# A change to a kernel

A Trainium2 kernel in raw Bass. Each change is traced through the code before it is run; then its result is given, and at the end why.

## The inputs

From the reference program:

~~~python
kernel_name = 'mk_adj_resnorm_d2_adj_r2_5c8205'
~~~

The reference program's inputs, by name, type and shape:

~~~text
x: float32 [2048, 256]
adj: int32 [2048, 2048]
nodemask: int32 [2048]
L0_gnn_h_target: float32 [2048, 256]
L0_gnn_ln1_scale: float32 [256]
L0_gnn_ln1_bias: float32 [256]
L0_gnn_Wq: float32 [256, 256]
L0_gnn_bq: float32 [256]
L0_gnn_Wk: float32 [256, 256]
L0_gnn_bk: float32 [256]
L0_gnn_Wv: float32 [256, 256]
L0_gnn_bv: float32 [256]
L0_gnn_Wo: float32 [256, 256]
L0_gnn_bo: float32 [256]
L0_gnn_ln2_scale: float32 [256]
L0_gnn_ln2_bias: float32 [256]
L0_gnn_W1: float32 [256, 1024]
L0_gnn_W2: float32 [1024, 256]
L1_gnn_W_w: float32 [256, 256]
L1_gnn_W_b: float32 [256]
L1_gnn_a: float32 [64, 1]
~~~

## The kernel

This version passes the check below. Parts that the changes do not touch are left out, as marked.

~~~python
import concourse.bass as bass
from concourse import mybir
from contextlib import ExitStack
P = 128
N = 2048
D = 256
H = 8
HD = D // H
NT = N // P
NC = D // P
# ... lines 11 to 16 stand in the diff
NEG = -1e30
EMPTY = -1e29
SLOPE = 0.2
AR = 4
def build(nc, ln1_sc, ln1_bc, bqc_d, Wbc, x, h_target, adj_s, nodemask, ln1_s, ln1_b, Wq, Wk, bk, Wv, bv, Wo, bo,
          ln2_s, ln2_b, W1, W2, Ww, WwT, Wb, att_a, out):
    f32, bf16, i32 = mybir.dt.float32, mybir.dt.bfloat16, mybir.dt.int32
    ALU, ACT, AX = mybir.AluOpType, mybir.ActivationFunctionType, mybir.AxisListType
    ds = bass.ds
    with ExitStack() as ctx:
        def sb(name, shape, dt=f32):
            return ctx.enter_context(nc.sbuf_tensor(name, shape, dt))
# ... lines 29 to 32 left out
        xs = sb("xs", [P, NT, D])
        ht = sb("ht", [P, NT, D])
        krows = sb("krows", [P, NT, D])
        vrows = sb("vrows", [P, NT, H * VW])
        qT = sb("qT", [P, NT, NC, P])
        macc = sb("macc", [P, NT, H])
        vmean = sb("vmean", [P, D])
        k_dram = [nc.dram_tensor(f"k_dram{l}", (N, D), f32).ap() for l in range(2)]
        v_dram = [nc.dram_tensor(f"v_dram{l}", (N, H * VW), f32).ap() for l in range(2)]
# ... lines 42 to 45 left out
        w2 = sb("w2", [P, NF, D])
        wwT = sb("wwT", [P, NC, D + NS])
        ww = sb("ww", [P, NC, D])
        ablk = sb("ablk", [P, NC, NS])
# ... lines 50 to 54 left out
        s2bc = sb("s2bc", [P, D])
        b2bc = sb("b2bc", [P, D])
        bh = sb("bh", [P, D + NS])
# ... lines 58 to 62 left out
        tm = sb("tm", [P, NT])
        identf = sb("identf", [P, P])
# ... lines 65 to 68 left out
        before = sb("before", [P, P], bf16)
        nhalf = sb("nhalf", [P, 2 * NT])
# ... lines 71 to 82 left out
        mv = sb("mv", [P, 2 * NT, 2])
        mv4 = sb("mv4", [P, 4, 2])
        ve = sb("ve", [P, 2 * NT])
        rstd = sb("rstd", [P, 2 * NT])
# ... lines 87 to 104 left out
        done = sb("done", [NT, NU + 2])
# ... lines 106 to 114 left out
        Oacc = sb("Oacc", [P, NT, H * VW])
# ... lines 116 to 120 left out
        Vg = [sb(f"Vg{r}", [P, H * VW]) for r in range(2)]
        Mg = [sb(f"Mg{r}", [P, P], i32) for r in range(2)]
        Mb = [sb(f"Mb{r}", [P, P], bf16) for r in range(2)]
        qz = [sb(f"qz{r}", [P, H, P]) for r in range(2)]
        KTs = [sb(f"KTs{r}", [P, D]) for r in range(2)]
        Z = [sb(f"Z{r}", [P, H * P]) for r in range(2)]
        Y = sb("Y", [P, H * P])
        Pr = [sb(f"Pr{r}", [P, H * P]) for r in range(2)]
        PTs = [sb(f"PTs{r}", [P, H * P]) for r in range(2)]
        mu = sb("mu", [P, H])
        mnew = sb("mnew", [P, H])
        dm = [sb(f"dm{r}", [P, H]) for r in range(2)]
# ... lines 133 to 144 stand in the diff
        x1s = sb("x1s", [P, 2, D])
        x1T = sb("x1T", [P, 2, NC, P])
        qrow = sb("qrow", [P, 2, D])
        ctx.close()
        ctx = whole
        pS = [pb(f"pS{r}", [P, H * P]) for r in range(2)]
        pPT = pb("pPT", [P, H * P])
        pKT = pb("pKT", [P, 512])
        pO = pb("pO", [P, 512])
# ... lines 154 to 157 left out
        ve_ready, rstd_ready = sem("ve_ready"), sem("rstd_ready")
# ... lines 159 to 162 left out
        kv_stored = [sem("kv_stored0"), sem("kv_stored1")]
# ... lines 164 to 168 left out
        carrier = sem("carrier")
        out_done = sem("out_done")
        S = []
        for l in range(2):
            S.append({n: sem(f"{n}_{l}") for n in (
                "k_got0", "k_got1", "v_got0", "v_got1", "m_got0", "m_got1", "q_got0", "q_got1",
                "listed", "vlisted", "mask_ready", "kt_ready", "kt_done", "s_ready", "s_free",
# ... lines 176 to 184 stand in the diff
            e.drain().then_inc(phase, 1)
            e.wait_ge(phase, 5 * k)
        def wait_alone(e, semaphore, value):
            e.wait_ge(semaphore, value)
            e.sem_inc(carrier, 1)
        def heads(ap, w):
# ... lines 191 to 196 stand in the diff
            np_ = sp.value_load(npair[0:1, 0:1], min_val=1, max_val=NU // 2)
            def bring(u, r):
                j = sp.value_load(utile[0:1, ds(u + 1, 1)], min_val=0, max_val=NT - 1)
                sp.wait_ge(s["s_ready"], u + 1)
                for a in range(4):
                    rows = slice(HD * a, HD * a + HD)
                    sp.dma_start(qz[r][rows, a:H:4, :],
                                 qT[rows, ds(j, 1), :, :].rearrange("p o c t -> p (o c) t")
                                 ).then_inc(s[f"q_got{r}"], 16)
            sp.wait_ge(s["q_clear"], 1)
            bring(0, 0)
            bring(1, 1)
            with sp.Fori(0, np_) as p:
                bring(p * 2 + 2, 0)
                bring(p * 2 + 3, 1)
            for r in range(2):
                wait_alone(sp, s[f"q_got{r}"], (np_ + 1) * 64)
        @block.sync
        def _(sp):
            sp.dma_start(xs[:, :, :], x.rearrange("(p a) d -> p a d", a=NT)).then_inc(ld_x, 16)
            sp.dma_start(ht[:, :, :], h_target.rearrange("(p a) d -> p a d", a=NT)).then_inc(ld_h, 16)
            adj_v = adj_s.rearrange("(p i j) a -> p i (j a)", i=NT, j=NT)
            for r in range(AR):
                sp.dma_start(adjb[r][:, :], adj_v[:, r, :]).then_inc(adj_ld[r], 16)
            with sp.Fori(1, NT // AR) as it:
                for r in range(AR):
                    sp.wait_ge(adj_used, it * AR + (r + 1 - AR))
                    sp.dma_start(adjb[r][:, :], adj_v[:, ds(it * AR + r, 1), :].rearrange(
                        "p i n -> p (i n)")).then_inc(adj_ld[r], 16)
# ... lines 226 to 240 stand in the diff
            def sources(u, r):
                c = g.value_load(ucol[0:1, ds(u, 1)], min_val=0, max_val=NU)
                wait_alone(g, s["mask_ready"], u + 1)
                wait_alone(g, s["kt_ready"], u + 1)
                g.tensor_copy(urow[r][:, 0:1], srow[:, ds(c, 1)])
                g.tensor_copy(uinv[r][:, :], invalid[:, ds(c, 1)])
                g.tensor_copy(urow[r][:, 1:2], mrow[:, ds(c, 1)]).then_inc(s["listed"], 1)
# ... lines 248 to 251 left out
                g.indirect_dma_start(Kg[r][:, :], None, k_dram[l],
                                     bass.IndirectOffsetOnAxis(ap=urow[r][:, 0:1], axis=0)
                                     ).then_inc(s[f"k_got{r}"], 16)
            def source_values(u, r):
# ... lines 256 to 259 left out
                g.indirect_dma_start(Vg[r][:, :], None, v_dram[l],
# ... lines 261 to 268 left out
            with g.Fori(0, np_) as p:
# ... lines 270 to 279 left out
        def _(g):
            g.memset(identf[:, :], 0.0)
# ... lines 282 to 284 left out
            g.memset(nhalf[:, :], -0.5)
            g.memset(ablk[:, :, :], 0.0)
            g.memset(vrows[:, :, :], 1.0)
# ... lines 288 to 298 left out
            g.affine_select(out=identf[:, :], in_=identf[:, :], compare_op=ALU.not_equal, fill=1.0,
# ... lines 300 to 303 left out
            g.wait_ge(ve_ready, 1)
            g.tensor_tensor(rstd[:, :], ve[:, :], nhalf[:, :], ALU.pow).then_inc(rstd_ready, 1)
            g.wait_ge(ld_small, SMALL)
            g.drain().then_inc(ht_done, 2)
            g.tensor_tensor(bobc[:, :], bobc[:, :], b1bc[:, :], ALU.add)
            g.drain()
            with g.Fori(0, NT // AR) as it:
                for k in range(AR):
                    j = it * AR + k
                    row = ht[:, ds(j, 1), :].rearrange("p o d -> p (o d)")
                    g.wait_ge(xn_ready, j + 1)
                    g.tensor_tensor(row, xn[k % 2][:, 1, :], s1bc[:, :], ALU.mult)
                    g.drain().then_inc(ht_done, 1)
                    g.tensor_tensor(row, row, bobc[:, :], ALU.add)
                wait_alone(g, kv_done, it * AR + (AR + 2))
                store_rows(g, 0, it * AR, AR)
            g.wait_ge(kv_stored[0], 32 * NT // AR)
            meet(g, 1)
            pool_attention(g, 0)
            meet(g, 2)
            g.memset(krows[:, :, :], 0.0)
            g.memset(qrow[:, :, :], 0.0)
            g.drain()
            g.memset(krows[:, :, 0:D:HD], 1.0)
# ... lines 328 to 344 stand in the diff
            m = M[1]
            with g.Fori(0, NT // 2) as it:
                g.wait_ge(m["ve_ready"], it + 1)
                g.tensor_tensor(rstd[:, 0:2], ve[:, 0:2], nhalf[:, 0:2], ALU.pow
                                ).then_inc(m["rstd_ready"], 1)
                wait_alone(g, m["out_ready"], it + 1)
                g.dma_start(out.rearrange("(p a) d -> p a d", a=NT)[:, ds(it * 2, 2), :],
                            ht[:, ds(it * 2, 2), :]).then_inc(out_done, 16)
        def bcast(ap):
            return ap.partition_broadcast(P)
        def act_attention(act, l):
# ... lines 356 to 361 left out
            def keys(u, r):
                act.wait_ge(s["kt_ready"], u + 3)
                act.wait_ge(s["s_ready"], u + 1)
                act.activation(KTs[r][:, :], pKT[:, 0:D], ACT.Copy).then_inc(s["kt_done"], 1)
            def slope(u):
                act.wait_ge(s["s_ready"], u + 3)
                act.wait_ge(s["s_free"], u + 2)
                act.activation(Y[:, :], pS_of(u)[:, :], ACT.Copy, scale=SLOPE).then_inc(s["y_ready"], 1)
# ... lines 370 to 374 left out
            def transposed(u, r):
                act.wait_ge(s["pt_ready"], u + 3)
                act.wait_ge(s["pv_done"], u + 1)
                act.activation(PTs[r][:, :], pPT[:, :], ACT.Copy).then_inc(s["pt_done"], 1)
            def pS_of(u):
                return pS[0] if u is None else pS[parity[0]]
# ... lines 381 to 385 left out
            with act.Fori(0, np_) as p:
# ... lines 387 to 395 left out
        def _(act):
            def small(dst, src):
                act.dma_start(dst, src).then_inc(ld_small, 16)
            for c in range(NC):
                rows = slice(P * c, P * c + P)
                act.dma_start(wkv[:, c, 0:D], Wk[rows, :]).then_inc(ld_w, 16)
                act.dma_start(wkv[:, c, D:2 * D], Wv[rows, :]).then_inc(ld_w, 16)
                act.dma_start(wq[:, c, :], Wq[rows, :]).then_inc(ld_w, 16)
# ... lines 404 to 413 left out
            for q in range(4):
                small(acol[HD * q:HD * (q + 1), :], att_a)
            small(bh[:, 0:D], bcast(Wb))
# ... lines 417 to 420 left out
            act.dma_start(wwT[:, :, 0:D], WwT.rearrange("(c p) n -> p c n", p=P)).then_inc(ld_late, 16)
            act.dma_start(s2bc[:, :], bcast(ln2_s)).then_inc(ld_late, 16)
            act.dma_start(b2bc[:, :], bcast(ln2_b)).then_inc(ld_late, 16)
# ... lines 424 to 426 left out
            with act.Fori(0, NT // 2) as it:
                def scale(j, r):
                    act.wait_ge(tx_ready, j + 1)
                    act.wait_ge(hT_used, j + 1)
                    for i in range(2):
                        for c in range(NC):
                            last = act.activation(
                                hT[r][:, i, c, :], pS[r][:, (2 * i + c) * P:(2 * i + c + 1) * P],
                                ACT.Identity, bias=b1c[:, c:c + 1], scale=s1c[:, c:c + 1])
                    last.then_inc(hT_ready, 1)
                def queries(j, r):
                    act.wait_ge(qp_ready, j + 1)
                    for c in range(NC):
                        last = act.activation(
                            qT[:, ds(j, 1), c, :].rearrange("p o t -> p (o t)"),
                            (pKT, pO)[r][:, c * P:(c + 1) * P],
                            ACT.Identity, bias=bqc[:, c:c + 1], scale=float(HD) ** -0.5)
                    last.then_inc(q_done, 1)
                for r in range(2):
                    scale(it * 2 + r, r)
                for r in range(2):
                    queries(it * 2 + r, r)
            meet(act, 1)
# ... lines 450 to 473 stand in the diff
            m = M[1]
            with act.Fori(0, NT // 2) as it:
                act.wait_ge(m["neg_ready"], it + 1)
                act.activation(tmpr[:, :, :], tmpr[:, :, :], ACT.Exp).then_inc(m["exp_ready"], 1)
        def vector_attention(v, l):
            s = S[l]
            np_ = v.value_load(npair[0:1, 0:1], min_val=1, max_val=NU // 2)
            v.memset(macc[:, :, :], NEG)
            v.memset(Oacc[:, :, :], 0.0)
            v.memset(ea[1][:, :], 1.0)
            v.memset(pO[:, 0:H * VW], 0.0)
# ... lines 485 to 492 left out
            def running_maximum(j, scores):
                old = macc[:, ds(j, 1), :].rearrange("p o h -> p (o h)")
                v.tensor_reduce(mu[:, :], heads(scores, P), AX.X, ALU.max)
# ... lines 496 to 499 left out
            def softmax(u, r):
                j = v.value_load(utile[0:1, ds(u + 1, 1)], min_val=0, max_val=NT - 1)
                scores = pS[r][:, :]
                if l == 0:
                    v.wait_ge(s["s_ready"], u + 3)
                else:
                    v.wait_ge(s["y_ready"], u + 1)
# ... lines 507 to 512 left out
                v.tensor_tensor(dm[r][:, :], old, mnew[:, :], ALU.subtract)
                v.tensor_tensor(heads(Z[r][:, :], P), heads(scores, P),
                                mnew[:, :].unsqueeze(2).broadcast_to([P, H, P]), ALU.subtract
# ... lines 516 to 518 left out
            def merge(u, r):
                j = v.value_load(utile[0:1, ds(u + 1, 1)], min_val=0, max_val=NT - 1)
                mine = Oacc[:, ds(j, 1), :].rearrange("p o w -> p (o w)")
                v.wait_ge(s["ea_done"], u + 2)
                v.tensor_tensor(heads(mine, VW), heads(mine, VW),
                                ea[r][:, :].unsqueeze(2).broadcast_to([P, H, VW]), ALU.mult)
                v.drain()
                v.wait_ge(s["pv_done"], u + 3)
                v.tensor_tensor(mine, mine, pO[:, 0:H * VW], ALU.add).then_inc(s["merged"], 1)
            half_of = [0]
            mask(0, 0)
            with v.Fori(0, np_) as p:
                half_of[0] = p
                mask(p * 2 + 1, 1)
                softmax(p * 2, 0)
                merge(p * 2 - 1, 1)
                half_of[0] = p + 1
                mask(p * 2 + 2, 0)
                softmax(p * 2 + 1, 1)
# ... lines 538 to 560 stand in the diff
        def statistics(v, rows, ready):
            v.drain()
            for k in range(2):
                v.bn_stats(stats[:, k, :], rows[:, k, :])
            v.drain()
            for k in range(2):
                v.bn_aggr(mv[:, k, :], stats[:, k, :])
            v.drain()
# ... lines 569 to 621 stand in the diff
                v.tensor_scalar(tmpr[:, :, :], ctxr[:, :, :], 0.0, None, ALU.min
                                ).then_inc(m["neg_ready"], 1)
                v.scalar_tensor_tensor(y[:, :, :].rearrange("p k d -> p (k d)"),
                                       ctxr[:, :, :].rearrange("p k d -> p (k d)"), 0.0,
                                       xs[:, ds(j0, 2), :].rearrange("p k d -> p (k d)"),
                                       ALU.max, ALU.add)
                v.drain()
                v.wait_ge(m["exp_ready"], it + 1)
                v.scalar_tensor_tensor(y[:, :, :].rearrange("p k d -> p (k d)"),
                                       tmpr[:, :, :].rearrange("p k d -> p (k d)"), -1.0,
                                       y[:, :, :].rearrange("p k d -> p (k d)"), ALU.add, ALU.add)
                statistics(v, y, m["ve_ready"])
                v.wait_ge(m["rstd_ready"], it + 1)
                for k in range(2):
                    v.tensor_scalar(ht[:, ds(j0 + k, 1), :].rearrange("p o d -> p (o d)"), y[:, k, :],
                                    mv[:, k, 0:1], rstd[:, k:k + 1], ALU.subtract, ALU.mult)
                v.drain().then_inc(m["out_ready"], 1)
        @block.vector
        def _(v):
            v.wait_ge(ld_x, 16)
            v.wait_ge(ld_h, 16)
            with v.Fori(0, NT // 2) as it:
                for k in range(2):
                    for i, src in enumerate((xs, ht)):
                        v.bn_stats(stats[:, 2 * k + i, :],
                                   src[:, ds(it * 2 + k, 1), :].rearrange("p o d -> p (o d)"))
# ... lines 648 to 651 left out
                v.tensor_copy(mv[:, ds(it * 4, 4), :], mv4[:, :, :])
            v.drain()
            v.tensor_scalar(ve[:, :], mv[:, :, 1], EPS, None, ALU.add).then_inc(ve_ready, 1)
            v.wait_ge(ld_small, SMALL)
            v.tensor_scalar(tm[:, :], nmi[:, :], 1.0, None, ALU.is_equal)
            v.tensor_scalar(bqc[:, :], bqc[:, :], float(HD) ** -0.5, None, ALU.mult)
            v.wait_ge(consts, 1)
            v.tensor_copy(identb[:, :], identf[:, :])
            v.tensor_scalar(negi[:, :, :], identf[:, :].unsqueeze(1).broadcast_to([P, 4, P]), NEG,
                            None, ALU.mult)
            for c in range(NC):
                for q in range(4):
                    rows = slice(HD * q, HD * q + HD)
                    for i in range(2):
                        h = i * H + 4 * c + q
                        v.tensor_copy(ablk[rows, c, h:h + 1], acol[rows, i:i + 1])
            v.tensor_copy(bhm[:, :, :], bhc[:, :].unsqueeze(2).broadcast_to([P, NC, P]))
            v.drain().then_inc(dconsts, 1)
            v.drain().then_inc(kv_done, 2)
            v.wait_ge(rstd_ready, 1)
            with v.Fori(0, NT // AR) as it:
                def normalise(j, r):
                    v.wait_ge(xn_used, j + 1)
                    v.wait_ge(ht_done, j + 1)
                    for i, src in enumerate((xs, ht)):
                        last = v.tensor_scalar(
                            xn[r][:, i, :], src[:, ds(j, 1), :].rearrange("p o d -> p (o d)"),
                            mv[:, ds(j * 2 + i, 1), 0:1].rearrange("p o d -> p (o d)"),
                            rstd[:, ds(j * 2 + i, 1)], ALU.subtract, ALU.mult)
# ... lines 681 to 686 left out
                def keys_values(j, r):
                    v.wait_ge(kvp_ready, j + 1)
                    kvp = pPT[:, 512 * r:512 * r + 512]
                    v.scalar_tensor_tensor(krows[:, ds(j, 1), :].rearrange("p o d -> p (o d)"),
                                           kvp[:, 0:D], tm[:, ds(j, 1)], bkv[:, 0:D],
                                           ALU.mult, ALU.add)
                    v.scalar_tensor_tensor(values(vrows[:, ds(j, 1), :].rearrange("p o d -> p (o d)")),
                                           heads(kvp[:, D:2 * D], HD), tm[:, ds(j, 1)],
                                           heads(bkv[:, D:2 * D], HD),
                                           ALU.mult, ALU.add).then_inc(kv_done, 1)
                for half in range(AR // 2):
                    pair = [(it * AR + (2 * half + r), r) for r in range(2)]
                    for j, r in pair:
                        normalise(j, r)
                    for j, r in pair:
                        edges(j, 2 * half + r)
# ... lines 703 to 707 left out
            v.scalar_tensor_tensor(place[:, :], pS[0][:, 512:512 + NU], 1.0, any16[:, :],
                                   ALU.add, ALU.mult)
            v.drain()
            v.tensor_scalar(placei[:, :], place[:, :], float(P - 1), None, ALU.add)
# ... lines 712 to 718 left out
            v.tensor_tensor(pay[:, :, 1, :], hif[:, :].unsqueeze(2).broadcast_to([P, NU, NT]),
                            iob[:, :].unsqueeze(1).broadcast_to([P, NU, NT]), ALU.is_equal)
            v.drain()
            v.tensor_scalar(pay[:, :, 0, :], pay[:, :, 1, :], pvals[:, 0:1], None, ALU.mult)
            v.drain()
            v.tensor_tensor(pay[:, :, 1, :], pay[:, :, 1, :],
                            ioh[:, :].unsqueeze(2).broadcast_to([P, NU, NT]), ALU.mult)
            v.drain().then_inc(pay_ready, 1)
            with v.Fori(0, NT // 2) as it:
# ... lines 728 to 749 left out
            v.scalar_tensor_tensor(mrow[:, 1:], srcf[:, :], float(NT), ioh[:, :], ALU.mult, ALU.add)
            v.tensor_scalar(nbf[:, :], pS[1][:, 512:512 + NT], float(P - 1), None, ALU.add)
# ... lines 752 to 759 left out
            v.tensor_tensor_scan(incl[:, :], tmp16[:, 0, :], nbf[:, :], 0.0, ALU.mult, ALU.add)
            v.drain()
            v.tensor_tensor(tmp16[:, 0, :], incl[:, :], identf[:, 0:NT], ALU.mult)
            v.tensor_tensor(tmp16[:, 1, :], nbf[:, :], identf[:, 0:NT], ALU.mult)
            v.drain()
            v.tensor_reduce(inclq[:, 0:2], tmp16[:, :, :], AX.X, ALU.add)
            v.memset(inclq[:, 2:3], 1.0)
            v.drain()
            v.tensor_scalar(done[:, :], iou[0:NT, :], inclq[0:NT, 0:1], None, ALU.is_ge
                            ).then_inc(done_ready, 1)
            v.wait_ge(rows_ready, 1)
            tile_of, units_before = pKT[0:1, 0:NU + 2], pO[0:1, 0:NU + 2]
            v.scalar_tensor_tensor(t0[:, :], tile_of, float(NT), iou[0:1, :], ALU.mult, ALU.add)
            v.tensor_scalar(t1[:, :], iou[0:1, :], incl[0:1, NT - 1:NT], None, ALU.is_lt)
            v.tensor_scalar(t2[:, :], tile_of, float(NT - 1), None, ALU.min)
            v.drain()
            v.scalar_tensor_tensor(t0[:, :], t0[:, :], 1.0, units_before, ALU.add, ALU.subtract)
            v.memset(utile[:, 0:1], 0)
            v.tensor_copy(utile[:, 1:], t2[:, :])
            v.tensor_scalar(t3[:, :], incl[0:1, NT - 1:NT], 1.0, None, ALU.add)
            v.drain()
            v.tensor_tensor(ucol[:, :], t0[:, :], t1[:, :], ALU.mult)
# ... lines 782 to 787 left out
            for c in range(NC):
                v.tensor_copy(wwT[:, c, D:D + NS], pPT[:, 512 + NS * c:512 + NS * (c + 1)])
            v.tensor_copy(bh[:, D:D + NS], pPT[:, 512 + 2 * NS:512 + 3 * NS])
            v.wait_ge(vm_ready, 1)
            v.tensor_copy(vmean[:, :], pS[0][:, 0:D])
# ... lines 793 to 800 left out
        def mean_values(pe):
            for j in range(NT):
                last = pe.matmul(heads(pS[0][:, 0:D], HD), onesm[:, :], values(vrows[:, j, :]),
                                 start=(j == 0), stop=(j == NT - 1))
            last.then_inc(vm_ready, 1)
        def tensor_attention(pe, l):
# ... lines 807 to 812 left out
            def turn_keys(u, r, half):
                pe.wait_ge(s[f"k_got{r}"], half * 16 + 16)
                pe.wait_ge(s["kt_done"], u + 1)
                for c in range(NC):
                    last = pe.transpose(pKT[:, c * P:(c + 1) * P], Kg[r][:, c * P:(c + 1) * P],
                                        identf[:, :])
                last.then_inc(s["kt_ready"], 1)
            def scores(u, r, half):
                pe.wait_ge(s["mask_ready"], u + 3)
                pe.wait_ge(s["s_free" if l else "z_ready"], u + 1)
                pe.wait_ge(s[f"q_got{r}"], half * 64 + 64)
                for b in range(2):
                    pe.matmul(pS[r][:, 512 * b:512 * (b + 1)], Mb[r][:, :],
# ... lines 826 to 828 left out
                for h in range(H):
                    last = pe.matmul(pS[r][:, h * P:(h + 1) * P], qz[r][:, h, :],
# ... lines 831 to 833 left out
            def turn_weights(u, r):
                pe.wait_ge(s["exp_done"], u + 3)
                pe.wait_ge(s["pt_done"], u + 1)
                for h in range(H):
                    last = pe.transpose(pPT[:, h * P:(h + 1) * P], Pr[r][:, h * P:(h + 1) * P],
                                        identf[:, :])
                last.then_inc(s["pt_ready"], 1)
            def weigh(u, r, half):
                pe.wait_ge(s["pt_done"], u + 2)
                pe.wait_ge(s[f"v_got{r}"], half * 16 + 16)
                pe.wait_ge(s["merged"], u + 1)
                for h in range(H):
                    last = pe.matmul(pO[:, h * VW:(h + 1) * VW], PTs[r][:, h * P:(h + 1) * P],
                                     Vg[r][:, h * VW:(h + 1) * VW], start=True, stop=True)
# ... lines 848 to 850 left out
            turn_keys(1, 1, 0)
            with pe.Fori(0, np_) as p:
                for r in range(2):
                    u = p * 2 + r
                    scores(u + 1, 1 - r, p + r)
                    turn_weights(u, r)
                    turn_keys(u + 2, r, p + 1)
# ... lines 858 to 886 stand in the diff
                                         w1[:, c, f * P:(f + 1) * P],
                                         yT[:, c, :, :].rearrange("p k t -> p (k t)"),
# ... lines 889 to 922 stand in the diff
            pe.drain().then_inc(xn_used, 2)
            pe.drain().then_inc(hT_used, 2)
            pe.wait_ge(consts, 1)
            pe.wait_ge(ld_w, 16 * 6)
            with pe.Fori(0, NT // 2) as it:
                def turn(j, r):
                    pe.wait_ge(xn_ready, j + 1)
                    pe.wait_ge(hT_ready, j + 1)
                    for i in range(2):
                        for c in range(NC):
                            last = pe.transpose(pS[r][:, (2 * i + c) * P:(2 * i + c + 1) * P],
                                                xn[r][:, i, c * P:(c + 1) * P], identf[:, :])
                    last.then_inc(tx_ready, 1)
                    pe.drain().then_inc(xn_used, 1)
                def project(j, r):
                    pe.wait_ge(hT_ready, j + 3)
                    pe.wait_ge(kv_done, j + 1)
                    for c in range(NC):
                        last = pe.matmul(pPT[:, 512 * r:512 * r + 512], hT[r][:, 0, c, :],
# ... lines 942 to 944 left out
                    for f in range(NC):
                        for c in range(NC):
                            last = pe.matmul((pKT, pO)[r][:, f * P:(f + 1) * P],
# ... lines 948 to 951 left out
                for r in range(2):
                    turn(it * 2 + r, r)
# ... lines 954 to 959 left out
            pe.matmul(pS[0][:, 512:512 + NU], before[:, :], any16[:, :], start=True, stop=False,
                      skip_group_check=True)
            for i in range(NT - 1):
                mine = any16[:, NT * i:NT * (i + 1)]
                last = pe.matmul(pS[0][:, 512 + NT * (i + 1):512 + NU].rearrange("p (n j) -> p n j", j=NT),
                                 ones16[:, :], mine.unsqueeze(1).broadcast_to([P, NT - 1 - i, NT]),
                                 start=False, stop=(i == NT - 2), skip_group_check=True)
            for i in range(NT):
                last = pe.matmul(pS[1][:, 512:512 + NT], ones16[:, :], any16[:, NT * i:NT * (i + 1)],
# ... lines 969 to 972 left out
            with pe.Fori(0, NT // 2) as it:
                for r in range(2):
                    j = it * 2 + r
                    pe.wait_ge(oh_ready, j + 1)
                    for i in range(NT):
                        last = pe.matmul(pPT[:, ds(j * 2 * NT, 2 * NT)], oneh[r][:, i, :],
# ... lines 979 to 983 left out
            pe.matmul(pKT[0:1, 0:NU + 2], inclq[0:NT, 2:3], done[:, :], start=True, stop=True)
            pe.matmul(pO[0:1, 0:NU + 2], inclq[0:NT, 1:2], done[:, :], start=True, stop=True
                      ).then_inc(rows_ready, 1)
            pe.wait_ge(ld_late, 16 * 7)
            for c in range(NC):
                for o in range(NC):
                    pe.matmul(pPT[:, 512 + NS * c:512 + NS * (c + 1)], ww[:, o, c * P:(c + 1) * P],
                              ablk[:, o, :], start=(o == 0), stop=(o == NC - 1))
            for o in range(NC):
                last = pe.matmul(pPT[:, 512 + 2 * NS:512 + 3 * NS], bhm[:, o, :], ablk[:, o, :],
# ... lines 994 to 1003 left out
def kernel(x, adj, nodemask, L0_gnn_h_target, L0_gnn_ln1_scale, L0_gnn_ln1_bias, L0_gnn_Wq,
# ... lines 1005 to 1010 left out
    def by_chunk(a, width):
# ... lines 1012 to 1014 left out
    host = dict(x=x, h_target=L0_gnn_h_target, adj_s=adj_s, nodemask=nodemask,
# ... lines 1016 to 1019 left out
                ln1_sc=by_chunk(L0_gnn_ln1_scale, P), ln1_bc=by_chunk(L0_gnn_ln1_bias, P),
                bqc_d=by_chunk(L0_gnn_bq, P), Wbc=by_chunk(L1_gnn_W_b, P),
                att_a=by_chunk(L1_gnn_a, HD))
# ... lines 1023 to 1030 left out
~~~

## The check

Each version is built for the chip and then run in the instruction-level simulator with its race detector on. The run must end, and the outputs must be finite and agree with the reference within bounds. A version can fail by a data race, a semaphore race, a deadlock, NaN or inf, wrong values, a read of memory that it has not written, or a refusal by the build. The simulator fills memory that was never written with NaN and refuses most reads of bytes that still belong to an earlier tile. The race detector takes semaphore waits and drains, with what follows from them, as order. Queue order serves between TensorE's matmuls and transposes, except in the row-tile case below; on another engine it does not order a compute instruction's write after an earlier compute instruction's read, whatever the distance. It also counts as data races, when nothing orders them, two engines on one PSUM bank and 32-partition quadrant, reads included; two matmuls from different row tiles of one tiling mode into one bank and quadrant; and two Pool instructions in which different Q7 cores both read or both write the same 16 partitions, the cores being counted from each operand's start partition. A wait on an engine's compute instruction covers its earlier compute instructions. Most reads of SBUF or PSUM bytes last written under another tensor's name are refused, padding included.

## Change 1, to the kernel above

~~~diff
--- before.py
+++ after.py
@@ -11,6 +11,7 @@
 FF = 4 * D
 NF = FF // P
 VW = HD + 1
+PAIRS = NT // 2
 NU = NT * NT
 NS = 2 * H
 EPS = 1e-5
@@ -133,12 +134,14 @@
         ea = [sb(f"ea{r}", [P, H]) for r in range(2)]
         ctx.close()
         ctx = ExitStack()
-        e8 = sb("e8", [P, 2, H])
-        w8 = sb("w8", [P, 2, H])
-        l8 = sb("l8", [P, 2, H])
+        e8 = sb("e8", [P, NT, H])
+        w8 = sb("w8", [P, NT, H])
+        l8 = sb("l8", [P, NT, H])
         ctxr = sb("ctxr", [P, 2, D])
         tmpr = sb("tmpr", [P, 2, D])
+        z = sb("z", [P, 2, D])
         y = sb("y", [P, 2, D])
+        yx = sb("yx", [P, 2, D])
         ctxT = sb("ctxT", [P, 2, NC, P])
         yT = sb("yT", [P, NC, 2, P])
         h1 = sb("h1", [P, NF, 2 * P])
@@ -176,9 +179,9 @@
                 "y_ready", "z_ready", "exp_done", "ea_done", "pt_ready", "pt_done",
                 "pv_done", "merged", "q_clear")})
         M = [{n: sem(f"{n}_m{l}") for n in (
-            "ctx_ready", "ctxT_ready", "ctxT_done", "wo_ready", "z_done", "ve_ready", "rstd_ready",
-            "y_ready", "yT_ready", "yT_done", "h1_ready", "h1_done", "ff_ready", "ff_done",
-            "x1_ready", "x1_kept", "x1T_ready", "x1T_done", "h_ready", "h_done", "qrow_ready",
+            "w8_ready", "ctx_ready", "ctxT_ready", "ctxT_done", "wo_ready", "ve_ready",
+            "rstd_ready", "y_ready", "yT_ready", "yT_done", "h1_ready", "h1_done", "ff_ready",
+            "yx_ready", "x1_ready", "x1T_ready", "x1T_done", "h_ready", "h_done",
             "qrT_ready", "qT_done", "neg_ready", "exp_ready", "out_ready")} for l in range(2)]
         block = ctx.enter_context(nc.Block())
         def meet(e, k):
@@ -191,6 +194,11 @@
             return ap.rearrange("p (h w) -> p h w", w=w)
         def values(ap):
             return heads(ap, VW)[:, :, 0:HD]
+        def store_rows(g, l, j, n):
+            g.dma_start(k_dram[l].rearrange("(p a) w -> p a w", a=NT)[:, ds(j, n), :],
+                        krows[:, ds(j, n), :]).then_inc(kv_stored[l], 16)
+            g.dma_start(v_dram[l].rearrange("(p a) w -> p a w", a=NT)[:, ds(j, n), :],
+                        vrows[:, ds(j, n), :]).then_inc(kv_stored[l], 16)
         SMALL = 16 * 15
         def sync_attention(sp, l):
             s = S[l]
@@ -226,15 +234,14 @@
             meet(sp, 1)
             sync_attention(sp, 0)
             meet(sp, 2)
+            with sp.Fori(0, PAIRS) as i:
+                sp.wait_ge(M[0]["h_done"], i * 2 + 2)
+                store_rows(sp, 1, i * 2, 2)
+            sp.wait_ge(kv_stored[1], 32 * PAIRS)
             meet(sp, 3)
             sync_attention(sp, 1)
             meet(sp, 4)
             sp.wait_ge(out_done, 16 * NT // 2)
-        def store_rows(g, l, j, n):
-            g.dma_start(k_dram[l].rearrange("(p a) w -> p a w", a=NT)[:, ds(j, n), :],
-                        krows[:, ds(j, n), :]).then_inc(kv_stored[l], 16)
-            g.dma_start(v_dram[l].rearrange("(p a) w -> p a w", a=NT)[:, ds(j, n), :],
-                        vrows[:, ds(j, n), :]).then_inc(kv_stored[l], 16)
         def pool_attention(g, l):
             s = S[l]
             np_ = g.value_load(npair[0:1, 0:1], min_val=1, max_val=NU // 2)
@@ -328,17 +335,40 @@
             g.memset(qrow[:, :, 1:D:HD], 1.0)
             g.drain().then_inc(consts, 1)
             m = M[0]
-            g.drain().then_inc(m["x1_kept"], 1)
-            with g.Fori(0, NT // 2) as it:
-                for half in range(2):
-                    g.wait_ge(m["ve_ready"], it * 2 + (half + 1))
-                    g.tensor_tensor(rstd[:, 0:2], ve[:, 0:2], nhalf[:, 0:2], ALU.pow
-                                    ).then_inc(m["rstd_ready"], 1)
-                wait_alone(g, m["x1_ready"], it + 1)
-                g.tensor_copy(xs[:, ds(it * 2, 2), :], x1s[:, :, :]).then_inc(m["x1_kept"], 1)
-                wait_alone(g, m["h_done"], it * 2 + 2)
-                store_rows(g, 1, it * 2, 2)
-            g.wait_ge(kv_stored[1], 32 * NT // 2)
+            def average(i):
+                for k in range(2):
+                    mine = Oacc[:, ds(i * 2 + k, 1), :].rearrange("p o w -> p (o w)")
+                    g.tensor_tensor(heads(ctxr[:, k, :], HD), values(mine),
+                                    w8[:, ds(i * 2 + k, 1), :].rearrange("p o h -> p (o h)")
+                                    .unsqueeze(2).broadcast_to([P, H, HD]), ALU.mult)
+                    g.tensor_tensor(heads(tmpr[:, k, :], HD), heads(vmean[:, :], HD),
+                                    e8[:, ds(i * 2 + k, 1), :].rearrange("p o h -> p (o h)")
+                                    .unsqueeze(2).broadcast_to([P, H, HD]), ALU.mult)
+                g.drain()
+                g.tensor_tensor(ctxr[:, :, :], ctxr[:, :, :], tmpr[:, :, :], ALU.add
+                                ).then_inc(m["ctx_ready"], 1)
+            def rsqrt(count):
+                g.wait_ge(m["ve_ready"], count)
+                g.tensor_tensor(rstd[:, 0:2], ve[:, 0:2], nhalf[:, 0:2], ALU.pow
+                                ).then_inc(m["rstd_ready"], 1)
+            def residual(i):
+                g.wait_ge(m["y_ready"], i + 1)
+                g.tensor_tensor(yx[:, :, :], y[:, :, :], xs[:, ds(i * 2, 2), :], ALU.add
+                                ).then_inc(m["yx_ready"], 1)
+            g.wait_ge(m["w8_ready"], 1)
+            average(0)
+            rsqrt(1)
+            average(1)
+            residual(0)
+            rsqrt(2)
+            with g.Fori(1, PAIRS - 1) as i:
+                rsqrt(i * 2 + 1)
+                average(i + 1)
+                residual(i)
+                rsqrt(i * 2 + 2)
+            rsqrt(PAIRS * 2 - 1)
+            residual(PAIRS - 1)
+            rsqrt(PAIRS * 2)
             meet(g, 3)
             pool_attention(g, 1)
             meet(g, 4)
@@ -450,24 +480,46 @@
             act_attention(act, 0)
             meet(act, 2)
             m = M[0]
-            with act.Fori(0, NT // 2) as it:
-                act.wait_ge(m["ctxT_ready"], it + 1)
-                act.activation(ctxT[:, :, :, :].rearrange("p k c t -> p (k c t)"), pS[0][:, 0:512],
-                               ACT.Copy).then_inc(m["ctxT_done"], 1)
-                act.wait_ge(m["yT_ready"], it + 1)
-                act.activation(yT[:, :, :, :].rearrange("p c k t -> p (c k t)"), pS[1][:, 0:512],
-                               ACT.Copy).then_inc(m["yT_done"], 1)
+            def turned(i, src, dst, ready, done):
+                act.wait_ge(m[ready], i + 1)
+                act.activation(dst, src, ACT.Copy).then_inc(m[done], 1)
+            def turned_ctx(i):
+                turned(i, pS[0][:, 0:512], ctxT[:, :, :, :].rearrange("p k c t -> p (k c t)"),
+                       "ctxT_ready", "ctxT_done")
+            def turned_y(i):
+                turned(i, pS[1][:, 0:512], yT[:, :, :, :].rearrange("p c k t -> p (c k t)"),
+                       "yT_ready", "yT_done")
+            def turned_x1(i):
+                act.wait_ge(m["x1_ready"], i + 1)
+                act.activation(xs[:, ds(i * 2, 2), :], x1s[:, :, :], ACT.Copy)
+                turned(i, pKT[:, :], x1T[:, :, :, :].rearrange("p k c t -> p (k c t)"),
+                       "x1T_ready", "x1T_done")
+            def turned_q(i):
+                turned(i, pKT[:, :], qT[:, ds(i * 2, 2), :, :].rearrange("p k c t -> p (k c t)"),
+                       "qrT_ready", "qT_done")
+            def gelu(i):
                 for f in range(NF // 2):
-                    act.wait_ge(m["h1_ready"], it * (NF // 2) + (f + 1))
+                    act.wait_ge(m["h1_ready"], i * (NF // 2) + (f + 1))
                     act.activation(h1[:, 2 * f:2 * f + 2, :].rearrange("p f t -> p (f t)"),
                                    (pS[1][:, 512:1024], pPT[:, 0:512])[f % 2],
                                    ACT.Gelu_apprx_tanh).then_inc(m["h1_done"], 1)
-                act.wait_ge(m["x1T_ready"], it + 1)
-                act.activation(x1T[:, :, :, :].rearrange("p k c t -> p (k c t)"), pKT[:, :],
-                               ACT.Copy).then_inc(m["x1T_done"], 1)
-                act.wait_ge(m["qrT_ready"], it + 1)
-                act.activation(qT[:, ds(it * 2, 2), :, :].rearrange("p k c t -> p (k c t)"),
-                               pKT[:, :], ACT.Copy).then_inc(m["qT_done"], 1)
+            act.drain().then_inc(m["qT_done"], 1)
+            turned_ctx(0)
+            turned_y(0)
+            gelu(0)
+            turned_ctx(1)
+            turned_y(1)
+            with act.Fori(1, PAIRS - 1) as i:
+                gelu(i)
+                turned_x1(i - 1)
+                turned_ctx(i + 1)
+                turned_y(i + 1)
+                turned_q(i - 1)
+            gelu(PAIRS - 1)
+            turned_x1(PAIRS - 2)
+            turned_q(PAIRS - 2)
+            turned_x1(PAIRS - 1)
+            turned_q(PAIRS - 1)
             meet(act, 3)
             act_attention(act, 1)
             meet(act, 4)
@@ -538,23 +590,26 @@
                 merge(p * 2, 0)
             v.drain()
             merge(np_ * 2 - 1, 1)
+        def averaging_weights(v, ready):
+            sums = Oacc[:, :, :].rearrange("p j (h w) -> p j h w", w=VW)[:, :, :, HD]
+            v.tensor_scalar(e8[:, :, :], macc[:, :, :], EMPTY, None, ALU.is_lt)
+            v.drain()
+            v.tensor_tensor(l8[:, :, :], e8[:, :, :], sums, ALU.add)
+            v.tensor_scalar(w8[:, :, :], e8[:, :, :], -1.0, 1.0, ALU.mult, ALU.add)
+            v.drain()
+            v.reciprocal(l8[:, :, :], l8[:, :, :])
+            v.drain()
+            v.tensor_tensor(w8[:, :, :], w8[:, :, :], l8[:, :, :], ALU.mult).then_inc(ready, 1)
         def averages(v, j0, dst):
-            last = Oacc[:, ds(j0, 2), :].rearrange("p k (h w) -> p k h w", w=VW)
-            v.tensor_scalar(e8[:, :, :], macc[:, ds(j0, 2), :], EMPTY, None, ALU.is_lt)
-            v.drain()
-            v.tensor_tensor(l8[:, :, :], e8[:, :, :], last[:, :, :, HD], ALU.add)
-            v.tensor_scalar(w8[:, :, :], e8[:, :, :], -1.0, 1.0, ALU.mult, ALU.add)
-            v.drain()
-            v.reciprocal(l8[:, :, :], l8[:, :, :])
-            v.drain()
-            v.tensor_tensor(w8[:, :, :], w8[:, :, :], l8[:, :, :], ALU.mult)
-            v.drain()
             for k in range(2):
-                mine = Oacc[:, ds(j0 + k, 1), :].rearrange("p o w -> p (o w)")
-                v.tensor_tensor(heads(dst[:, k, :], HD), values(mine),
-                                w8[:, k, :].unsqueeze(2).broadcast_to([P, H, HD]), ALU.mult)
+                j = ds(j0 + k, 1)
+                v.tensor_tensor(heads(dst[:, k, :], HD),
+                                values(Oacc[:, j, :].rearrange("p o w -> p (o w)")),
+                                w8[:, j, :].rearrange("p o h -> p (o h)").unsqueeze(2)
+                                .broadcast_to([P, H, HD]), ALU.mult)
                 v.tensor_tensor(heads(tmpr[:, k, :], HD), heads(vmean[:, :], HD),
-                                e8[:, k, :].unsqueeze(2).broadcast_to([P, H, HD]), ALU.mult)
+                                e8[:, j, :].rearrange("p o h -> p (o h)").unsqueeze(2)
+                                .broadcast_to([P, H, HD]), ALU.mult)
             v.drain()
             v.tensor_tensor(dst[:, :, :], dst[:, :, :], tmpr[:, :, :], ALU.add)
             v.drain()
@@ -569,53 +624,64 @@
             v.tensor_scalar(ve[:, 0:2], mv[:, 0:2, 1], EPS, None, ALU.add).then_inc(ready, 1)
         def between(v):
             m = M[0]
+            def norm2(i, count):
+                v.wait_ge(m["wo_ready"], i + 1)
+                v.tensor_tensor(z[:, :, :], pS[0][:, 512:1024].rearrange("p (k d) -> p k d", k=2),
+                                ht[:, ds(i * 2, 2), :], ALU.add)
+                statistics(v, z, m["ve_ready"])
+                v.wait_ge(m["rstd_ready"], count)
+                for k in range(2):
+                    v.tensor_scalar(y[:, k, :], z[:, k, :], mv[:, k, 0:1], rstd[:, k:k + 1],
+                                    ALU.subtract, ALU.mult)
+                v.drain()
+                for k in range(2):
+                    v.scalar_tensor_tensor(y[:, k, :], y[:, k, :], tm[:, ds(i * 2 + k, 1)],
+                                           s2bc[:, :], ALU.mult, ALU.mult)
+                v.drain()
+                for k in range(2):
+                    v.scalar_tensor_tensor(y[:, k, :], b2bc[:, :], tm[:, ds(i * 2 + k, 1)],
+                                           y[:, k, :], ALU.mult, ALU.add)
+                v.drain().then_inc(m["y_ready"], 1)
+            def norm3(i, count):
+                v.wait_ge(m["yx_ready"], i + 1)
+                v.wait_ge(m["ff_ready"], i + 1)
+                v.tensor_tensor(z[:, :, :], pPT[:, 512:1024].rearrange("p (k d) -> p k d", k=2),
+                                yx[:, :, :], ALU.add)
+                statistics(v, z, m["ve_ready"])
+                v.wait_ge(m["rstd_ready"], count)
+                for k in range(2):
+                    v.tensor_scalar(x1s[:, k, :], z[:, k, :], mv[:, k, 0:1], rstd[:, k:k + 1],
+                                    ALU.subtract, ALU.mult)
+                v.drain().then_inc(m["x1_ready"], 1)
+            def values_scores(i):
+                for k in range(2):
+                    v.wait_ge(m["h_ready"], i * 2 + (k + 1))
+                    j, h = i * 2 + k, (pO, pS[1])[k]
+                    v.tensor_tensor(values(vrows[:, ds(j, 1), :].rearrange("p o d -> p (o d)")),
+                                    heads(h[:, 0:D], HD), heads(bh[:, 0:D], HD), ALU.add)
+                    v.tensor_tensor(qrow[:, k, 0:D:HD], h[:, D:D + H], bh[:, D:D + H], ALU.add)
+                    v.tensor_tensor(krows[:, ds(j, 1), 1:D:HD].rearrange("p o h -> p (o h)"),
+                                    h[:, D + H:D + NS], bh[:, D + H:D + NS], ALU.add)
+                    v.drain().then_inc(m["h_done"], 1)
+            averaging_weights(v, m["w8_ready"])
             v.wait_ge(ld_late, 16 * 7)
             v.wait_ge(consts, 2)
-            with v.Fori(0, NT // 2) as it:
-                j0 = it * 2
-                averages(v, j0, ctxr)
-                v.drain().then_inc(m["ctx_ready"], 1)
-                v.wait_ge(m["wo_ready"], it + 1)
-                v.tensor_tensor(ctxr[:, :, :], pS[0][:, 512:1024].rearrange("p (k d) -> p k d", k=2),
-                                ht[:, ds(j0, 2), :], ALU.add).then_inc(m["z_done"], 1)
-                statistics(v, ctxr, m["ve_ready"])
-                v.wait_ge(m["rstd_ready"], it * 2 + 1)
-                for k in range(2):
-                    v.tensor_scalar(y[:, k, :], ctxr[:, k, :], mv[:, k, 0:1], rstd[:, k:k + 1],
-                                    ALU.subtract, ALU.mult)
-                    v.tensor_scalar(tmpr[:, k, :], b2bc[:, :], tm[:, ds(j0 + k, 1)], None, ALU.mult)
-                v.drain()
-                for k in range(2):
-                    v.scalar_tensor_tensor(y[:, k, :], y[:, k, :], tm[:, ds(j0 + k, 1)], s2bc[:, :],
-                                           ALU.mult, ALU.mult)
-                v.drain()
-                v.tensor_tensor(y[:, :, :], y[:, :, :], tmpr[:, :, :], ALU.add)
-                v.drain().then_inc(m["y_ready"], 1)
-                v.wait_ge(m["ff_ready"], it + 1)
-                v.tensor_tensor(ctxr[:, :, :], pPT[:, 512:1024].rearrange("p (k d) -> p k d", k=2),
-                                y[:, :, :], ALU.add)
-                v.drain().then_inc(m["ff_done"], 1)
-                v.tensor_tensor(ctxr[:, :, :], ctxr[:, :, :], xs[:, ds(j0, 2), :], ALU.add)
-                statistics(v, ctxr, m["ve_ready"])
-                v.wait_ge(m["rstd_ready"], it * 2 + 2)
-                v.wait_ge(m["x1_kept"], it + 1)
-                for k in range(2):
-                    v.tensor_scalar(x1s[:, k, :], ctxr[:, k, :], mv[:, k, 0:1], rstd[:, k:k + 1],
-                                    ALU.subtract, ALU.mult)
-                v.drain().then_inc(m["x1_ready"], 1)
-                for k in range(2):
-                    v.wait_ge(m["h_ready"], it * 2 + (k + 1))
-                    j = j0 + k
-                    v.tensor_tensor(values(vrows[:, ds(j, 1), :].rearrange("p o d -> p (o d)")),
-                                    heads(pO[:, 0:D], HD), heads(bh[:, 0:D], HD), ALU.add)
-                    v.tensor_tensor(qrow[:, k, 0:D:HD], pO[:, D:D + H], bh[:, D:D + H], ALU.add)
-                    v.tensor_tensor(krows[:, ds(j, 1), 1:D:HD].rearrange("p o h -> p (o h)"),
-                                    pO[:, D + H:D + NS], bh[:, D + H:D + NS], ALU.add)
-                    v.drain().then_inc(m["h_done"], 1)
+            norm2(0, 1)
+            norm2(1, 2)
+            with v.Fori(1, PAIRS - 1) as i:
+                norm3(i - 1, i * 2 + 1)
+                values_scores(i - 1)
+                norm2(i + 1, i * 2 + 2)
+            norm3(PAIRS - 2, PAIRS * 2 - 1)
+            values_scores(PAIRS - 2)
+            norm3(PAIRS - 1, PAIRS * 2)
+            values_scores(PAIRS - 1)
             v.wait_ge(vm_ready, 2)
             v.tensor_copy(vmean[:, :], pS[0][:, 0:D])
         def ending(v):
             m = M[1]
+            averaging_weights(v, m["w8_ready"])
+            v.drain()
             with v.Fori(0, NT // 2) as it:
                 j0 = it * 2
                 averages(v, j0, ctxr)
@@ -858,29 +924,30 @@
                     weigh(u, r, p)
         def dense(pe):
             m = M[0]
-            with pe.Fori(0, NT // 2) as it:
-                pe.wait_ge(m["ctx_ready"], it + 1)
-                for k in range(2):
-                    for c in range(NC):
-                        last = pe.transpose(pS[0][:, (2 * k + c) * P:(2 * k + c + 1) * P],
-                                            ctxr[:, k, c * P:(c + 1) * P], identf[:, :])
-                last.then_inc(m["ctxT_ready"], 1)
-                pe.wait_ge(m["ctxT_done"], it + 1)
+            def turn(dst, rows, order, ready):
+                for b, (k, c) in enumerate(order):
+                    last = pe.transpose(dst[:, b * P:(b + 1) * P], rows[:, k, c * P:(c + 1) * P],
+                                        identf[:, :])
+                last.then_inc(ready, 1)
+            by_tile = [(k, c) for k in range(2) for c in range(NC)]
+            by_chunk = [(k, c) for c in range(NC) for k in range(2)]
+            def project_out(i):
+                pe.wait_ge(m["ctx_ready"], i + 1)
+                turn(pS[0], ctxr, by_tile, m["ctxT_ready"])
+                pe.wait_ge(m["ctxT_done"], i + 1)
                 for k in range(2):
                     for c in range(NC):
                         last = pe.matmul(pS[0][:, 512 + D * k:512 + D * (k + 1)], ctxT[:, k, c, :],
                                          wo[:, c, :], start=(c == 0), stop=(c == NC - 1))
                 last.then_inc(m["wo_ready"], 1)
-                pe.wait_ge(m["y_ready"], it + 1)
-                for c in range(NC):
-                    for k in range(2):
-                        last = pe.transpose(pS[1][:, (2 * c + k) * P:(2 * c + k + 1) * P],
-                                            y[:, k, c * P:(c + 1) * P], identf[:, :])
-                last.then_inc(m["yT_ready"], 1)
-                pe.wait_ge(m["yT_done"], it + 1)
+            def turn_y(i):
+                pe.wait_ge(m["y_ready"], i + 1)
+                turn(pS[1], y, by_chunk, m["yT_ready"])
+            def widen(i):
+                pe.wait_ge(m["yT_done"], i + 1)
                 for f in range(NF):
                     if f % 2 == 0 and f >= 4:
-                        pe.wait_ge(m["h1_done"], it * (NF // 2) + (f // 2 - 1))
+                        pe.wait_ge(m["h1_done"], i * (NF // 2) + (f // 2 - 1))
                     bank = (pS[1][:, 512:1024], pPT[:, 0:512])[(f // 2) % 2]
                     for c in range(NC):
                         last = pe.matmul(bank[:, (f % 2) * 2 * P:(f % 2 + 1) * 2 * P],
@@ -889,34 +956,48 @@
                                          start=(c == 0), stop=(c == NC - 1))
                     if f % 2:
                         last.then_inc(m["h1_ready"], 1)
-                pe.wait_ge(m["h1_done"], it * (NF // 2) + NF // 2)
+            def narrow(i):
+                pe.wait_ge(m["h1_done"], i * (NF // 2) + NF // 2)
                 for k in range(2):
                     for f in range(NF):
                         last = pe.matmul(pPT[:, 512 + D * k:512 + D * (k + 1)],
                                          h1[:, f, k * P:(k + 1) * P], w2[:, f, :],
                                          start=(f == 0), stop=(f == NF - 1))
                 last.then_inc(m["ff_ready"], 1)
-                pe.wait_ge(m["x1_ready"], it + 1)
+            def project_values(i):
+                pe.wait_ge(m["x1_ready"], i + 1)
+                pe.wait_ge(m["qT_done"], i + 1)
+                turn(pKT, x1s, by_tile, m["x1T_ready"])
+                pe.wait_ge(m["x1T_done"], i + 1)
                 for k in range(2):
                     for c in range(NC):
-                        last = pe.transpose(pKT[:, (2 * k + c) * P:(2 * k + c + 1) * P],
-                                            x1s[:, k, c * P:(c + 1) * P], identf[:, :])
-                last.then_inc(m["x1T_ready"], 1)
-                pe.wait_ge(m["x1T_done"], it + 1)
-                for k in range(2):
-                    if k:
-                        pe.wait_ge(m["h_done"], it * 2 + 1)
-                    for c in range(NC):
-                        last = pe.matmul(pO[:, 0:D + NS], x1T[:, k, c, :], wwT[:, c, :],
+                        last = pe.matmul((pO, pS[1])[k][:, 0:D + NS], x1T[:, k, c, :], wwT[:, c, :],
                                          start=(c == 0), stop=(c == NC - 1))
                     last.then_inc(m["h_ready"], 1)
-                pe.wait_ge(m["h_done"], it * 2 + 2)
-                for k in range(2):
-                    for c in range(NC):
-                        last = pe.transpose(pKT[:, (2 * k + c) * P:(2 * k + c + 1) * P],
-                                            qrow[:, k, c * P:(c + 1) * P], identf[:, :])
-                last.then_inc(m["qrT_ready"], 1)
-                pe.wait_ge(m["qT_done"], it + 1)
+            def turn_queries(i):
+                pe.wait_ge(m["h_done"], i * 2 + 2)
+                turn(pKT, qrow, by_tile, m["qrT_ready"])
+            project_out(0)
+            turn_y(0)
+            widen(0)
+            project_out(1)
+            narrow(0)
+            turn_y(1)
+            with pe.Fori(1, PAIRS - 1) as i:
+                widen(i)
+                project_values(i - 1)
+                project_out(i + 1)
+                narrow(i)
+                pe.wait_ge(m["h_done"], i * 2)
+                turn_y(i + 1)
+                turn_queries(i - 1)
+            widen(PAIRS - 1)
+            project_values(PAIRS - 2)
+            narrow(PAIRS - 1)
+            turn_queries(PAIRS - 2)
+            project_values(PAIRS - 1)
+            turn_queries(PAIRS - 1)
+            pe.wait_ge(m["qT_done"], PAIRS + 1)
             mean_values(pe)
         @block.tensor
         def _(pe):
~~~

### Trace

1. Hunks in order.
 - Constants: `PAIRS = NT // 2` = 8.
 - SBUF: `e8`, `w8`, `l8` grow to [P, NT, H]; `z` and `yx` are new.
 - Semaphores: `z_done`, `ff_done`, `x1_kept`, `qrow_ready` go; `w8_ready`, `yx_ready` come.
 - `store_rows` moves up, and sync now stores the layer 1 rows.
 - Pool: `average`, `rsqrt`, `residual` on `ctxr`, `tmpr`, `rstd`, `yx`.
 - ACT: the four copies and `gelu` are reordered, and it writes `xs`.
 - Vector: weights for all tiles at once, then `norm2`, `norm3`, `values_scores`.
 - PE: pipelined `dense`; the second `h` goes to `pS[1][:, 0:272]`.

2. Space. Growth is 3·448 + 2·2048 = 5440 B in the group opened after `ctx.close()`. That group is 1536 (e8, w8, l8) + 10240 (five row buffers) + 4096 (ctxT, yT) + 8192 (h1) + 6144 = 30208 B. The attention group it follows holds at least qz 8192, Z 8192, Y 4096, Pr 8192, PTs 8192 and KTs 2048, already 38912 B. The peak does not move.

3. New names over old bytes. `z`, `yx`, `e8`, `l8`, `w8` and `tmpr` are each written in full before their first read. Phase 2 is closed by `meet`, with a drain on every engine. `Oacc` and `macc` were already read beside this group.

4. Weights. The chain is `e8`, drain, `l8` and `w8`, drain, reciprocal, drain, product with `then_inc(ready, 1)`. A wait on the product covers the earlier `e8` write. Pool waits for `w8_ready` 1. `sums` is [P, 16, 8] with step 33, matching `e8`. In `ending` a drain follows before `averages`.

5. Does PE now read `wo` before it has loaded? `ctx_ready` no longer follows Vector's `ld_late` wait. PE has its own `pe.wait_ge(ld_late, 16 * 7)` before the matmuls on `ww`, ahead of `dense`. Vector still waits `ld_late` and `consts` 2 before `s2bc` and `qrow`. That order survives.

6. `rstd` counts. Vector uses 1, 2, then 2i+1 and 2i+2 for i = 1..6 (3 to 14), then 15, 16. Pool issues rsqrt 1, 2, 3..14, 15, 16. Each `statistics` comes after the wait for the previous `rstd_ready`, so `ve` is not rewritten under Pool. Each new `rstd` write waits for a `ve_ready` that follows drained reads of the old one.

7. Can `average(i + 1)` overwrite `ctxr` under PE, or `tmpr` under Pool's own earlier add, since Pool queue order does not order a write after a read? Before average(1) Pool waits for `ve_ready` 1. That follows `wo_ready` 1, the transposes of `ctxr`, and `ctx_ready` 1 from the add. In the loop at i = 3, `ve_ready` 7 comes from norm3(2), after norm2(3), which waited for `wo_ready` 4. At i = 6, `ve_ready` 13 follows norm2(6) and `wo_ready` 7. Both buffers are closed by that chain.

8. `y` and `yx`. norm2(i+1) writes `y` after `rstd_ready` 2i+2; Pool issues that after residual(i), and the wait covers it. PE's turn_y(i) precedes project_out(i+1), whose `wo_ready` i+2 Vector has waited for. residual(i) rewrites `yx` after Pool waited for `ve_ready` 2i+1, which follows norm3(i-1)'s add and the drain in `statistics`. The tail has rsqrt(15) before residual(7). All are ordered.

9. `x1s` and `xs`. norm3(i) waits for `ff_ready` i+1. narrow(i) stands behind project_values(i-1), which waited `x1T_done` i; ACT's `xs` copy precedes that increment. ACT's write of `xs` pair i follows `x1_ready`, hence `yx_ready` i+1, hence Pool's read. For i = 7, narrow(7) follows project_values(6), so the tail agrees.

10. `pS[1]` lower bank, now shared by turned `y` and by `h` of k = 1. project_values(i-1) writes it after widen(i) waited `yT_done` i+1, so ACT's read is over. Vector reads it, and PE waits `h_done` 2i before turn_y(i+1). Next trip, widen(i+1) waits `yT_done` i+2 before `h` is written again. In the tail turn_queries(6) waits `h_done` 14 before project_values(7). Vector and ACT never hold the bank together. `pO` is closed by the same `h_done` waits.

11. Other banks. The upper half of `pS[0]`: project_out(i+1) follows turn_y(i), which waited `y_ready` i+1, after Vector's read. Lower: `ctxT_done` i+1 was waited. The upper half of `pPT`: narrow(i) follows `x1_ready` i, after norm3(i-1). widen's two banks are guarded by `h1_done` 4i+1 and 4i+2, and across pairs by narrow's 4i+4. `pKT`: x1 transposes wait `qT_done`, query transposes follow `x1T_done`.

12. `qT_done`. ACT's drain gives 1. project_values(0) needs 1; project_values(6) needs 7, with turned_q(0..5) giving 7; project_values(7) needs 8; the final wait needs 9 = 1 + 8. All come from one engine.

13. Stationary and moving buffers. ACT overwrites `h1`, `ctxT`, `yT` and `x1T` only after a ready count that a later PE instruction raises, so the previous matmuls are covered. `qrow`: values_scores(i) waits for `h_ready` from project_values(i), behind turn_queries(i-1).

14. Does the reordered schedule close a cycle? Trip i = 1: PE widen(1) needs turned_y(1), already queued after gelu(0). gelu(1) runs with widen(1). norm3(0) needs residual(0), narrow(0) and rsqrt(3), all free. project_values(0) pairs with turned_x1(0). average(2) feeds project_out(2) and turned_ctx(2). norm2(2) needs rsqrt(4), behind residual(1), which needs only `y_ready` 2. PE then does narrow(1), turn_y(2), turn_queries(0); ACT does turned_y(2), turned_q(0). The orders match. Tail: PE runs widen 7, values 6, narrow 7, queries 6, values 7, queries 7; ACT runs gelu 7, x1 6, q 6, x1 7, q 7. No cycle appears.

15. Sync stores. For pair i the wait is `h_done` 2i+2, raised on drains. Eight pairs of two DMAs give 256 = `32 * PAIRS`, waited before `meet(sp, 3)`. Only the full sum is used, as the Trainium skill's page on DMA asks. `krows` memsets lie behind `consts` 2.

16. Operands and values. Pool touches only SBUF, in line with the Trainium skill's PSUM page. The formula `(n·tm)·s2 + b2·tm` is unchanged, and ff + (y + x) only regroups the sum. `vmean` is rewritten after `vm_ready` 2, behind average(7) through PE.

17. Forecast. The riskiest new access is the `h` matmul into `pS[1]` between two turns of `y`; it is closed by `yT_done` i+1 on one side and `pe.wait_ge(m["h_done"], i * 2)` on the other. No fault was found, so a pass is expected; the remaining doubt lies in unprinted lines and builder limits.

Verdict before the run: it passes the check (chance of passing: 88 in 100).

### Result

The version passed the check.

## Why change 1 passed

A near version failed with a data race:

~~~text
RaceCondition: Single-core race (core 0)
READ(yx) without proper synchronization with prior op WRITE(yx) which is Pool instruction #380, but this READ is only synchronized with Pool instructions through #379.
Prior Instruction I-965 :  PL TensorTensor wait:S[y_ready_m0]>=8 out=[dt.float32@yx_set:[[512, 128], [1, 512]]] in=[dt.float32@y_set:[[512, 128], [1, 512]], dt.float32@xs_set+3584:[[4096, 128], [1, 512]]] op=AluOpType.add 
Current Instruction I-2586 : DVE TensorTensor wait:S[ff_ready_m0]>=8 out=[dt.float32@z_set:[[512, 128], [1, 512]]] in=[dt.float32@pPT_set+512:[[1024, 128], [1, 512]], dt.float32@yx_set:[[512, 128], [1, 512]]] op=AluOpType.add 
~~~

From that version to this one:

~~~diff
--- before.py
+++ after.py
@@ -182,5 +182,5 @@
             "w8_ready", "ctx_ready", "ctxT_ready", "ctxT_done", "wo_ready", "ve_ready",
             "rstd_ready", "y_ready", "yT_ready", "yT_done", "h1_ready", "h1_done", "ff_ready",
-            "x1_ready", "x1T_ready", "x1T_done", "h_ready", "h_done",
+            "yx_ready", "x1_ready", "x1T_ready", "x1T_done", "h_ready", "h_done",
             "qrT_ready", "qT_done", "neg_ready", "exp_ready", "out_ready")} for l in range(2)]
         block = ctx.enter_context(nc.Block())
@@ -354,5 +354,6 @@
             def residual(i):
                 g.wait_ge(m["y_ready"], i + 1)
-                g.tensor_tensor(yx[:, :, :], y[:, :, :], xs[:, ds(i * 2, 2), :], ALU.add)
+                g.tensor_tensor(yx[:, :, :], y[:, :, :], xs[:, ds(i * 2, 2), :], ALU.add
+                                ).then_inc(m["yx_ready"], 1)
             g.wait_ge(m["w8_ready"], 1)
             average(0)
@@ -643,4 +644,5 @@
                 v.drain().then_inc(m["y_ready"], 1)
             def norm3(i, count):
+                v.wait_ge(m["yx_ready"], i + 1)
                 v.wait_ge(m["ff_ready"], i + 1)
                 v.tensor_tensor(z[:, :, :], pPT[:, 512:1024].rearrange("p (k d) -> p k d", k=2),
~~~

The easiest place to break is the handover of `yx` from Pool to Vector. `residual(i)` writes it and `norm3(i)` reads it. Two lines keep it right: `.then_inc(m["yx_ready"], 1)` on Pool's add and `v.wait_ge(m["yx_ready"], i + 1)` before Vector's.

The near version lacked both. For pairs 0 to 6 another chain still covered the read. Pool issues `rsqrt(2i + 2)` after `residual(i)`, and Vector's `norm2(i + 1)` waits for that `rstd_ready` count before `norm3(i)`.

In the tail that cover ends. Pool runs `rsqrt(PAIRS * 2 - 1)`, `residual(PAIRS - 1)`, `rsqrt(PAIRS * 2)`. `norm3(7)` has then seen only `rstd_ready` 15, raised just before `residual(7)`. `ff_ready` 8 comes from PE, and nothing PE has waited for by then follows `residual(7)`.

The message names this pair: I-965 with `S[y_ready_m0]>=8` against I-2586 with `S[ff_ready_m0]>=8`. It says Vector is synchronized only through #379, while the write is #380. By the code's order, #379 is `rsqrt(15)`.

The deciding rule is that engines are ordered only by semaphores, and a wait on an engine's compute instruction covers that instruction and its earlier compute instructions, but not its later ones. It comes from the stated check, the message and the Trainium skill's architecture page.

The trace in hindsight. The forecast was right. The counts recomputed for `rstd_ready`, `qT_done`, `h1_done` and the 5440 B growth hold.

Step 9 uses the deciding fact, "hence yx_ready i+1, hence Pool's read", but only to protect `xs`. Step 8 closes only the rewriting of `yx`. No step tests Vector's read of it as its own question, and step 17 names the `pS[1]` bank as riskiest instead.

Step 5 rests partly on left-out lines, since the load of `wo` is not printed. Steps 2 and 3 rest partly on unprinted allocations. The pass settles these doubts for the check. A chip run is not run.

To carry over. When a pipelined loop hands a buffer between engines, check in the peeled last trip that the reader waits on the write itself, because a chain through a later instruction of the writer may cover every trip but the last.
